# Scan stage: carrying each state's last column between chunks, split between VectorE for the straight states and ScalarE for the side states

A Trainium2 kernel in raw Bass, reviewed for correctness before it was run.

## The reference

~~~python
import numpy as np
import jax
import jax.numpy as jnp
def _softmax(x, axis=-1):
    return jax.nn.softmax(x, axis=axis)
def _gelu(x):
    return jax.nn.gelu(x, approximate=True)
def _silu(x):
    return jax.nn.silu(x)
def _sigmoid(x):
    return jax.nn.sigmoid(x)
def _layernorm(x, axis=-1, eps=1e-05):
    m = jnp.mean(x, axis=axis, keepdims=True)
    v = jnp.var(x, axis=axis, keepdims=True)
    return (x - m) / jnp.sqrt(v + eps)
def _scatter_add(tgt, idx, src, axis=0):
    return tgt.at[idx].add(src)
def _segment_sum(src, seg, n):
    return jax.ops.segment_sum(src, seg, n)
kernel_name = 'mk_adaln_d1_jaxref_r2_f5b9ad'
def setup_inputs(seed: int=0):
    np.random.seed(seed)
    _w = jnp.asarray
    def _L0_attn_setup():
        import jax, jax.numpy as jnp
        import numpy as np
        from jax import lax
        D_MODEL = 512
        D_STATE = 16
        D_CONV = 4
        EXPAND = 2
        D_INNER = EXPAND * D_MODEL
        DT_RANK = (D_MODEL + 15) // 16
        BATCH = 1
        SEQ = 1024
        def _mamba(x, win, wconv, bconv, wx, wdt, bdt, Alog, Dp, wout):
            xz = x @ win.T
            u, z = jnp.split(xz, 2, axis=-1)
            uc = jnp.transpose(u, (0, 2, 1))
            uc = jnp.pad(uc, ((0, 0), (0, 0), (D_CONV - 1, 0)))
            uc = lax.conv_general_dilated(uc, wconv, window_strides=(1,), padding='VALID', feature_group_count=D_INNER, dimension_numbers=('NCH', 'OIH', 'NCH'))
            u = jax.nn.silu(jnp.transpose(uc, (0, 2, 1)) + bconv)
            dbc = u @ wx.T
            dt = dbc[..., :DT_RANK]
            Bm = dbc[..., DT_RANK:DT_RANK + D_STATE]
            Cm = dbc[..., DT_RANK + D_STATE:]
            delta = jax.nn.softplus(dt @ wdt.T + bdt)
            A = -jnp.exp(Alog)
            dA = jnp.exp(delta[..., None] * A)
            dBu = (delta * u)[..., None] * Bm[:, :, None, :]
            def step(h, t):
                dA_t, dBu_t, C_t = t
                h = dA_t * h + dBu_t
                return (h, jnp.einsum('bdn,bn->bd', h, C_t))
            h0 = jnp.zeros((x.shape[0], D_INNER, D_STATE), x.dtype)
            _, ys = lax.scan(step, h0, (jnp.swapaxes(dA, 0, 1), jnp.swapaxes(dBu, 0, 1), jnp.swapaxes(Cm, 0, 1)))
            y = jnp.swapaxes(ys, 0, 1) + u * Dp
            y = y * jax.nn.silu(z)
            return y @ wout.T
        key = jax.random.key(seed)
        ks = jax.random.split(key, 24)
        def p(k, shape, scale=0.02):
            return jax.random.normal(k, shape, dtype=jnp.float32) * scale
        inp = {'x': jax.random.normal(ks[0], (BATCH, SEQ, D_MODEL), dtype=jnp.float32)}
        for i, s in enumerate(['f', 'b']):
            o = 1 + i * 9
            inp[f'win_{s}'] = p(ks[o], (2 * D_INNER, D_MODEL))
            inp[f'wconv_{s}'] = p(ks[o + 1], (D_INNER, 1, D_CONV), 0.1)
            inp[f'bconv_{s}'] = p(ks[o + 2], (D_INNER,), 0.1)
            inp[f'wx_{s}'] = p(ks[o + 3], (DT_RANK + 2 * D_STATE, D_INNER))
            inp[f'wdt_{s}'] = p(ks[o + 4], (D_INNER, DT_RANK), 0.1)
            inp[f'bdt_{s}'] = p(ks[o + 5], (D_INNER,), 0.1)
            inp[f'Alog_{s}'] = jnp.log(jnp.tile(jnp.arange(1, D_STATE + 1, dtype=jnp.float32), (D_INNER, 1)))
            inp[f'Dp_{s}'] = jnp.ones((D_INNER,), dtype=jnp.float32)
            inp[f'wout_{s}'] = p(ks[o + 6], (D_MODEL, D_INNER))
        inp['wproj'] = p(ks[20], (D_MODEL, 2 * D_MODEL))
        inp['bproj'] = jnp.zeros((D_MODEL,), dtype=jnp.float32)
        return inp
    _L0_attn_in = _L0_attn_setup()
    def _L0_ffn_setup():
        import jax, jax.numpy as jnp
        import numpy as np
        BLOCK_SIZE = 32
        FP6_E2M3_MAX = 7.5
        def _build_fp6_e2m3_grid():
            vals = set()
            for bits in range(64):
                s = bits >> 5 & 1
                e = bits >> 3 & 3
                m = bits & 7
                v = m / 8.0 if e == 0 else (1.0 + m / 8.0) * 2.0 ** (e - 1)
                vals.add(-v if s else v)
            return np.array(sorted(vals), dtype=np.float32)
        _GRID = jnp.asarray(_build_fp6_e2m3_grid())
        def _nearest_on_grid(x, grid):
            idx = jnp.clip(jnp.searchsorted(grid, x), 0, grid.shape[0] - 1)
            idx_lo = jnp.maximum(idx - 1, 0)
            v_hi = grid[idx]
            v_lo = grid[idx_lo]
            return jnp.where(jnp.abs(x - v_lo) <= jnp.abs(x - v_hi), v_lo, v_hi)
        def _mx_quantize(t, eps=1e-30):
            rows, K = t.shape
            blocks = t.reshape(rows, K // BLOCK_SIZE, BLOCK_SIZE)
            scales = jnp.maximum(jnp.max(jnp.abs(blocks), axis=-1) / FP6_E2M3_MAX, eps)
            q = _nearest_on_grid(blocks / scales[..., None], _GRID)
            return (q, scales)
        key = jax.random.key(seed)
        k1, k2, k3 = jax.random.split(key, 3)
        x = jax.random.normal(k1, (8, 4096, 512), dtype=jnp.float32)
        weight = jax.random.normal(k2, (512, 512), dtype=jnp.float32) * 0.02
        bias = jax.random.normal(k3, (512,), dtype=jnp.float32) * 0.02
        return {'x': x, 'weight': weight, 'bias': bias}
    _L0_ffn_in = _L0_ffn_setup()
    _L0_c = _w((lambda *s: np.random.randn(*s).astype(np.float32) * 0.05)(2, 512))
    _L0_wmod = _w((lambda *s: np.random.randn(*s).astype(np.float32) * 0.05)(512, 6 * 512) * 512 ** (-0.5))
    _d = {'L0_attn_x': _L0_attn_in['x'], 'L0_attn_win_f': _L0_attn_in['win_f'], 'L0_attn_wconv_f': _L0_attn_in['wconv_f'], 'L0_attn_bconv_f': _L0_attn_in['bconv_f'], 'L0_attn_wx_f': _L0_attn_in['wx_f'], 'L0_attn_wdt_f': _L0_attn_in['wdt_f'], 'L0_attn_bdt_f': _L0_attn_in['bdt_f'], 'L0_attn_Alog_f': _L0_attn_in['Alog_f'], 'L0_attn_Dp_f': _L0_attn_in['Dp_f'], 'L0_attn_wout_f': _L0_attn_in['wout_f'], 'L0_attn_win_b': _L0_attn_in['win_b'], 'L0_attn_wconv_b': _L0_attn_in['wconv_b'], 'L0_attn_bconv_b': _L0_attn_in['bconv_b'], 'L0_attn_wx_b': _L0_attn_in['wx_b'], 'L0_attn_wdt_b': _L0_attn_in['wdt_b'], 'L0_attn_bdt_b': _L0_attn_in['bdt_b'], 'L0_attn_Alog_b': _L0_attn_in['Alog_b'], 'L0_attn_Dp_b': _L0_attn_in['Dp_b'], 'L0_attn_wout_b': _L0_attn_in['wout_b'], 'L0_attn_wproj': _L0_attn_in['wproj'], 'L0_attn_bproj': _L0_attn_in['bproj'], 'L0_ffn_weight': _L0_ffn_in['weight'], 'L0_ffn_bias': _L0_ffn_in['bias'], 'L0_c': _L0_c, 'L0_wmod': _L0_wmod}
    _x0 = _d['L0_attn_x']
    _d['L0_attn_x'] = jax.random.normal(jax.random.fold_in(jax.random.key(seed), 1), (2, 4096, 512), dtype=_x0.dtype)
    del _x0
    return _d
def reference(L0_attn_x, L0_attn_win_f, L0_attn_wconv_f, L0_attn_bconv_f, L0_attn_wx_f, L0_attn_wdt_f, L0_attn_bdt_f, L0_attn_Alog_f, L0_attn_Dp_f, L0_attn_wout_f, L0_attn_win_b, L0_attn_wconv_b, L0_attn_bconv_b, L0_attn_wx_b, L0_attn_wdt_b, L0_attn_bdt_b, L0_attn_Alog_b, L0_attn_Dp_b, L0_attn_wout_b, L0_attn_wproj, L0_attn_bproj, L0_ffn_weight, L0_ffn_bias, L0_c, L0_wmod):
    def _L0_attn_ref(x, win_f, wconv_f, bconv_f, wx_f, wdt_f, bdt_f, Alog_f, Dp_f, wout_f, win_b, wconv_b, bconv_b, wx_b, wdt_b, bdt_b, Alog_b, Dp_b, wout_b, wproj, bproj):
        import jax, jax.numpy as jnp
        import numpy as np
        from jax import lax
        D_MODEL = 512
        D_STATE = 16
        D_CONV = 4
        EXPAND = 2
        D_INNER = EXPAND * D_MODEL
        DT_RANK = (D_MODEL + 15) // 16
        BATCH = 1
        SEQ = 1024
        def _mamba(x, win, wconv, bconv, wx, wdt, bdt, Alog, Dp, wout):
            xz = x @ win.T
            u, z = jnp.split(xz, 2, axis=-1)
            uc = jnp.transpose(u, (0, 2, 1))
            uc = jnp.pad(uc, ((0, 0), (0, 0), (D_CONV - 1, 0)))
            uc = lax.conv_general_dilated(uc, wconv, window_strides=(1,), padding='VALID', feature_group_count=D_INNER, dimension_numbers=('NCH', 'OIH', 'NCH'))
            u = jax.nn.silu(jnp.transpose(uc, (0, 2, 1)) + bconv)
            dbc = u @ wx.T
            dt = dbc[..., :DT_RANK]
            Bm = dbc[..., DT_RANK:DT_RANK + D_STATE]
            Cm = dbc[..., DT_RANK + D_STATE:]
            delta = jax.nn.softplus(dt @ wdt.T + bdt)
            A = -jnp.exp(Alog)
            dA = jnp.exp(delta[..., None] * A)
            dBu = (delta * u)[..., None] * Bm[:, :, None, :]
            def step(h, t):
                dA_t, dBu_t, C_t = t
                h = dA_t * h + dBu_t
                return (h, jnp.einsum('bdn,bn->bd', h, C_t))
            h0 = jnp.zeros((x.shape[0], D_INNER, D_STATE), x.dtype)
            _, ys = lax.scan(step, h0, (jnp.swapaxes(dA, 0, 1), jnp.swapaxes(dBu, 0, 1), jnp.swapaxes(Cm, 0, 1)))
            y = jnp.swapaxes(ys, 0, 1) + u * Dp
            y = y * jax.nn.silu(z)
            return y @ wout.T
        fwd = _mamba(x, win_f, wconv_f, bconv_f, wx_f, wdt_f, bdt_f, Alog_f, Dp_f, wout_f)
        bwd = jnp.flip(_mamba(jnp.flip(x, axis=1), win_b, wconv_b, bconv_b, wx_b, wdt_b, bdt_b, Alog_b, Dp_b, wout_b), axis=1)
        return jnp.concatenate([fwd, bwd], axis=-1) @ wproj.T + bproj
    def _L0_ffn_ref(x, weight, bias):
        import jax, jax.numpy as jnp
        import numpy as np
        BLOCK_SIZE = 32
        FP6_E2M3_MAX = 7.5
        def _build_fp6_e2m3_grid():
            vals = set()
            for bits in range(64):
                s = bits >> 5 & 1
                e = bits >> 3 & 3
                m = bits & 7
                v = m / 8.0 if e == 0 else (1.0 + m / 8.0) * 2.0 ** (e - 1)
                vals.add(-v if s else v)
            return np.array(sorted(vals), dtype=np.float32)
        _GRID = jnp.asarray(_build_fp6_e2m3_grid())
        def _nearest_on_grid(x, grid):
            idx = jnp.clip(jnp.searchsorted(grid, x), 0, grid.shape[0] - 1)
            idx_lo = jnp.maximum(idx - 1, 0)
            v_hi = grid[idx]
            v_lo = grid[idx_lo]
            return jnp.where(jnp.abs(x - v_lo) <= jnp.abs(x - v_hi), v_lo, v_hi)
        def _mx_quantize(t, eps=1e-30):
            rows, K = t.shape
            blocks = t.reshape(rows, K // BLOCK_SIZE, BLOCK_SIZE)
            scales = jnp.maximum(jnp.max(jnp.abs(blocks), axis=-1) / FP6_E2M3_MAX, eps)
            q = _nearest_on_grid(blocks / scales[..., None], _GRID)
            return (q, scales)
        batch_shape = x.shape[:-1]
        in_features = x.shape[-1]
        x2 = x.astype(jnp.float32).reshape(-1, in_features)
        w2 = weight.astype(jnp.float32)
        xq, xs = _mx_quantize(x2)
        wq, ws = _mx_quantize(w2)
        xd = (xq * xs[..., None]).reshape(x2.shape)
        wd = (wq * ws[..., None]).reshape(w2.shape)
        out = xd @ wd.T + bias
        return out.reshape(*batch_shape, -1)
    x = L0_attn_x
    mod = (_silu(L0_c) @ L0_wmod).reshape(L0_c.shape[0], 6, 1, -1)
    sa, ca, ga, sb, cb, gb = (mod[:, 0], mod[:, 1], mod[:, 2], mod[:, 3], mod[:, 4], mod[:, 5])
    ga = (2 * (ga >= 0) - 1) * jnp.maximum(jnp.abs(ga), 0.25)
    gb = (2 * (gb >= 0) - 1) * jnp.maximum(jnp.abs(gb), 0.25)
    h = _layernorm(x, axis=-1) * (1 + ca) + sa
    x = x + ga * _L0_attn_ref(h, L0_attn_win_f, L0_attn_wconv_f, L0_attn_bconv_f, L0_attn_wx_f, L0_attn_wdt_f, L0_attn_bdt_f, L0_attn_Alog_f, L0_attn_Dp_f, L0_attn_wout_f, L0_attn_win_b, L0_attn_wconv_b, L0_attn_bconv_b, L0_attn_wx_b, L0_attn_wdt_b, L0_attn_bdt_b, L0_attn_Alog_b, L0_attn_Dp_b, L0_attn_wout_b, L0_attn_wproj, L0_attn_bproj)
    h = _layernorm(x, axis=-1) * (1 + cb) + sb
    x = x + gb * _L0_ffn_ref(h, L0_ffn_weight, L0_ffn_bias)
    return x
_drawn_inputs = setup_inputs
def setup_inputs(seed=0):
    import zlib
    import numpy as np
    out = dict(_drawn_inputs(seed))
    spreads = {'L0_attn_Dp_f': (1.0, 0.2), 'L0_attn_Dp_b': (1.0, 0.2), 'L0_attn_bproj': (0.0, 0.1)}
    factors = {}
    for name, (base, spread) in spreads.items():
        noise = np.random.default_rng([zlib.crc32(name.encode()), seed]).standard_normal(out[name].shape)
        drawn = base * np.exp(spread * noise) if base else spread * noise
        out[name] = jnp.asarray(drawn.astype(out[name].dtype))
    for name, factor in factors.items():
        out[name] = (out[name] * factor).astype(out[name].dtype)
    return out
~~~

## The kernel before

This version failed with a data race:

~~~text
RaceCondition: Single-core race (core 0)
WRITE(scans) without proper synchronization with prior op READ(scans) which is Activation instruction #78, but this WRITE is only synchronized with Activation instructions through #74.
Prior Instruction I-16078 : ACT TensorCopy wait:S[hC_made]>=5 out=[dt.float32@state_set:[[128, 128], [1, 1]]] in=[dt.float32@scans_set+511:[[2048, 128], [1, 1]]]  update:S[state_saved]++1
Current Instruction I-16080 : ACT Activation wait:S[hC_made]>=5 out=[dt.float32@scans_set:[[2048, 128], [1, 512]]] in=[dt.float32@delta_set:[[1024, 128], [1, 512]], 0, dt.float32@A_set+4:[[256, 128], [1, 1]], 0] func=ActivationFunctionType.Exp  update:S[dA_made]++1
~~~

Parts that the change does not touch are left out, as marked.

~~~python
import concourse.bass as bass
from concourse import mybir
from contextlib import ExitStack
ACT = mybir.ActivationFunctionType
ALU = mybir.AluOpType
AX = mybir.AxisListType
EXP_LN = "natural_log_exp_and_others"
SILU = "silu_and_others"
f32 = mybir.dt.float32
u32 = mybir.dt.uint32
f8 = mybir.dt.float8e4
P = 128
D = 512
DI = 1024
N = 16
TAPS = 4
RANK = 32
L = 4096
NB = 2
ROWS = NB * L
T = 512
TT = T // P
KD = D // P
MT = DI // P
NQ = N // 2
POS = MT * NQ
CH_DIR = ROWS // T
CHUNKS = 2 * CH_DIR
CH_SEQ = L // T
HALO = TAPS - 1
W_U = T + HALO
BLK = 32
NBLK = D // BLK
FP6_MAX = 7.5
EPS = 1e-5
GRID = 64.0
TURNED = (1, 5, 9)
ASIDE = (3, 4, 7, 11)
LATE = 3
SIDE = tuple(sorted(TURNED + ASIDE))
STRAIGHT = [n for n in range(N) if n not in SIDE]
NS, NA, NT = len(STRAIGHT), len(ASIDE), len(TURNED)
PLACES = 4
JOINS = {n: min(n // 2 + LATE, NQ - 1) for n in ASIDE}
HC, HR = 4, NA
AHEAD = 6
GROUP = 32
NG = P // GROUP
assert MT * NS % HC == 0 and SIDE[-1] + PLACES < N
GENERAL = [
    ("D1", (0,), 0), ("Z0", (1, 2), 1), ("O0", (2, 2, 3, 3, 4, 4, 5, 5), 0), ("O1", (6, 6, 7, 7, 9, 9, 10, 10), 0),
    ("D2", (7,), 1), ("Z1", (9, 10), 1), ("O2", (11, 11, 12, 12, 13, 13, 14, 14), 0), ("D3", (15,), 1),
    ("O3", (15, 15, 17, 17, 18, 18, 19, 19), 0), ("Z2", (17, 18), 1), ("U0", (20, 20), 1), ("U1", (21, 21), 0),
    ("D4", (23,), 1), ("C0", (24,), 0), ("Z3", (25, 26), 1), ("U2", (26, 26), 0), ("C1", (28,), 0),
    ("U3", (28, 29), 1), ("C2", (31,), 0), ("D5", (31,), 1), ("U4", (33, 33), 0), ("Z4", (33, 34), 1), ("C3", (35,), 0),
    ("U5", (36, 36), 1), ("C4", (38,), 0), ("D6", (39,), 1), ("Z5", (40, 41), 0), ("U6", (41, 41), 1), ("C5", (43,), 0),
    ("U7", (43, 43), 1), ("C6", (45,), 0), ("D7", (47,), 1), ("C7", (48,), 0), ("Z6", (49, 50), 1),
    ("X", (50, 51, 53, 54), 0), ("K", (56,), 1), ("D0", (56,), 0), ("Z7", (58, 59), 0), ("H0", (58,), 1),
    ("H1", (60,), 1), ("H2", (61,), 0), ("H3", (62,), 1),
]
OWN_BANK = 2
PER_TILE = [(f"Y{(j - 1) % MT}", (j * NQ,), OWN_BANK) for j in range(MT)]
PER_TILE += [(f"T{j * N + n}", (j * NQ + n // 2 + 1,), OWN_BANK) for j in range(MT) for n in TURNED]
FIRST = {kind: k for k, kind in enumerate("YDZT")}
SCHEDULE = sorted(GENERAL + PER_TILE, key=lambda entry: (entry[1][0], FIRST.get(entry[0][0], len(FIRST))))
EV = len(SCHEDULE)
AT = {name: at for name, at, bank in SCHEDULE}
BANK = {name: bank for name, at, bank in SCHEDULE}
BY_END = [name for name, at, bank in sorted(SCHEDULE, key=lambda entry: entry[1][-1])]
NUM = {name: e for e, name in enumerate(BY_END)}
LAST = {}
for e, (name, at, bank) in enumerate(SCHEDULE):
    earlier = [other for other, _, b in SCHEDULE[:e] if b == bank]
    LAST[name] = (earlier[-1], False) if earlier else ([other for other, _, b in SCHEDULE if b == bank][-1], True)
MIDWAY = [f"Z{j}" for j in range(MT)] + [f"T{j * N + TURNED[-1]}" for j in range(MT)]
TAKE = {name: at[-1] + (2 if name[0] in "ZTUCDXK" else 1) for name, at, bank in SCHEDULE}
assert all(TAKE[name] <= POS - 1 for name in TAKE)
BY_ACT = [name for name in sorted(AT, key=lambda name: (TAKE[name], name not in MIDWAY, NUM[name])) if name[0] != "Y"]
EVA = len(BY_ACT)
NUM_ACT = {name: e for e, name in enumerate(BY_ACT)}
GATED = {7: (("Z", 0),), 15: (("Z", 1),), 23: (("Z", 2),), 31: (("C", 0), ("Z", 3)), 39: (("C", 2), ("Z", 4)),
         47: (("C", 4), ("Z", 5)), 52: (("C", 6), ("Z", 6)), 63: (("Z", 7),)}
assert all(TAKE[f"{kind}{m + (kind == 'C')}"] < p + (kind == "Z") and (kind == "C" or p // NQ == m) for p in GATED for kind, m in GATED[p])
assert sorted(m for p in GATED for kind, m in GATED[p] if kind == "C") == list(range(0, MT, 2))
assert sorted(m for p in GATED for kind, m in GATED[p] if kind == "Z") == list(range(MT))
PROLOGUE = (["H0", "H1", "H2", "H3", "U0", "U1", "U2", "C0", "U3", "C1", "U4", "C2", "U5", "C3", "U6", "C4", "U7", "C5",
             "C6", "C7", "X", "K", "D0", "H0'", "H1'", "H2'", "H3'"])
PRO = len(PROLOGUE)
PRO_NUM = {name: e for e, name in enumerate(PROLOGUE)}
assert all(LAST[name][0][0] != "Y" for name in LAST if LAST[name][1])
RING = 2
NORM_POS = 54
C_SCALE, C_SHIFT, C_KEEP, C_ROWS = 0, KD, 2 * KD, 2 * KD + 1
MODC = C_ROWS + 2 * TT
XR, XS = ROWS // P, ROWS // P // 2
def setup_stage(nc, io, dram):
    with ExitStack() as ctx:
        sb = lambda name, shape, dt=f32: ctx.enter_context(nc.sbuf_tensor(name, shape, dt))
        sem = lambda name: ctx.enter_context(nc.semaphore(name))
# ... lines 100 to 115 left out
        pf = ctx.enter_context(nc.psum_tensor("su_pf", [P, CH_DIR, 2 * TT], f32))
        pp = ctx.enter_context(nc.psum_tensor("su_ps", [P, 4, D], f32))
        pm = ctx.enter_context(nc.psum_tensor("su_pm", [P, 3 * KD, NB], f32))
# ... lines 119 to 131 left out
        BY = XR // 8
# ... lines 133 to 302 left out
def scan_stage(nc, io, dram):
    with ExitStack() as ctx:
        sb = lambda name, shape, dt=f32: ctx.enter_context(nc.sbuf_tensor(name, shape, dt))
        ps = lambda name, shape: ctx.enter_context(nc.psum_tensor(name, shape, f32))
        sem = lambda name: ctx.enter_context(nc.semaphore(name))
# ... lines 308 to 323 left out
        delta, du = sb("delta", [P, 2, T]), sb("du", [P, 2, T])
        dBu = sb("dBu", [P, AHEAD, 2, T])
        hC, hR, turned = sb("hC", [P, HC, T]), sb("hR", [P, HR, T]), sb("turned", [P, NT, T])
        CT = sb("CT", [P, 2, TT, N])
        yt = sb("yt", [P, T])
        state = sb("state", [P, MT * N])
        scans = ps("scans", [P, PLACES, T])
        dA = [scans[:, k, :] for k in range(PLACES)]
        yT = ps("yT", [P, T])
        bg = [ps("bg0", [P, T]), ps("bg1", [P, T]), ps("bg2", [P, T])]
# ... lines 334 to 338 left out
        wu_loaded, wt_loaded = ([sem(f"wu_loaded{k}") for k in range(RING)], [sem(f"wt_loaded{k}") for k in range(RING)])
        pre_stored, hist_stored, tapped_loaded = ([sem("pre_stored0"), sem("pre_stored1")], sem("hist_stored"),
                                                  sem("tapped_loaded"))
        wz_loaded, sk_loaded = ([sem(f"wz_loaded{k}") for k in range(2)], [sem(f"sk_loaded{k}") for k in range(2)])
        B_loaded, C_loaded = ([sem(f"B_loaded{q}") for q in range(NQ)], [sem(f"C_loaded{q}") for q in range(NQ)])
        dbc_stored, out_stored = sem("dbc_stored"), [sem("out_stored0"), sem("out_stored1")]
        ln_done = sem("ln_done")
        bg_ready, bg_free = sem("bg_ready"), sem("bg_free")
        cur_loaded, hist_made = sem("cur_loaded"), sem("hist_made")
        u_made, z_made = sem("u_made"), sem("z_made")
        dl_exp, dl_ln, delta_made, du_made = sem("dl_exp"), sem("dl_ln"), sem("delta_made"), sem("du_made")
        dA_made, dBu_made, h_made = sem("dA_made"), sem("dBu_made"), sem("h_made")
        hR_made, hR_used = sem("hR_made"), sem("hR_used")
        hC_made, hC_used, state_saved = sem("hC_made"), sem("hC_used"), sem("state_saved")
        yT_taken, gated = sem("yT_taken"), sem("gated")
        gain_loaded, tapped_too = sem("gain_loaded"), sem("tapped_too")
        block = ctx.enter_context(nc.Block())
        H0, C0, U0, R0, Z0, O0, DU0 = 2 * AHEAD, HC, HC, HR, 1, 16, 1
        ready = lambda i, name: i * EV + (PRO + NUM[name] + 1)
        freed = lambda i, name: i * EVA + (PRO + NUM_ACT[name] + 1)
        straight = lambda g, n: g * NS + (len([k for k in STRAIGHT if k < n]) + C0)
        aside = lambda g, n: g * NA + len([k for k in ASIDE if k < n])
        kept = lambda g, n: g * N + n + 1
        ring = lambda g, q: (g * NQ + q) % AHEAD
        place = lambda n: dA[n % PLACES]
        @block.sync
        def _(sp):
            def load_x(rows, row0):
                for tt in range(TT):
                    sp.dma_start(xin[:, tt, :], io[rows][bass.ds(row0 + tt * P, P), :]).then_inc(x_loaded, 16)
            def load_wu(d, m):
                sp.dma_start(win_u[:, m % RING].rearrange("p k c -> p (k c)"), io["win"][d, m]).then_inc(wu_loaded[m % RING], 16)
            def load_wt(d, m):
                sp.dma_start(wtap[:, m % RING].rearrange("p j c -> p (j c)"),
                             dram["wtap"][d, m]).then_inc(wt_loaded[m % RING], 16)
            def store_pre(par, m):
                sp.dma_start(dram["pre"][par, m][:, HALO:], pre[:, m % 2, :]).then_inc(pre_stored[m % 2], 16)
            def load_tapped(par, m, place=tapped, there=tapped_loaded):
                rows = dram["pre"][par, m].rearrange("(j c) w -> c j w", c=GROUP)
                for k in range(TAPS):
                    sp.dma_start(place[k * GROUP:(k + 1) * GROUP, :, :], rows[:, :, k:k + T]).then_inc(there, 16)
            def store_hist(par):
                sp.dma_start(dram["pre"][par].rearrange("m p w -> p m w")[:, :, 0:HALO], hist[:]).then_inc(hist_stored, 16)
# ... lines 382 to 387 left out
            def load_steps(d):
                sp.dma_start(wdt[:], io["wdtT"][d]).then_inc(wdt_loaded, 16)
                sp.dma_start(bdt[:], io["bdt"][:, d, :]).then_inc(wdt_loaded, 16)
            def load_BC(s, stored, last, turned, d):
                sp.dma_start(dram["bc"][s], dbc[RANK:RANK + 2 * N, :]).then_inc(dbc_stored, 16)
                sp.wait_ge(dbc_stored, stored)
                for q in range(NQ):
                    if last is not None:
                        sp.wait_ge(dBu_made, last * NQ + q + 1)
                    src = dram["bc"][s][2 * q:2 * q + 2, :].rearrange("n t -> (n t)")
                    sp.dma_start(Bb[:, 2 * q:2 * q + 2, :].rearrange("p n t -> p (n t)"),
                                 src.partition_broadcast(P)).then_inc(B_loaded[q], 16)
                    if last is not None:
                        if 2 * q in ASIDE or 2 * q + 1 in ASIDE:
                            sp.wait_ge(hR_used, aside(last, 2 * q + 2) + R0)
                        else:
                            sp.wait_ge(hC_made, straight(last, 2 * q + 2))
                    src = dram["bc"][s][N + 2 * q:N + 2 * q + 2, :].rearrange("n t -> (n t)")
                    sp.dma_start(Cb[:, 2 * q:2 * q + 2, :].rearrange("p n t -> p (n t)"),
# ... lines 407 to 493 left out
            for m in range(MT + 1):
# ... lines 495 to 503 left out
                if before >= 2:
                    sp.wait_ge(bg_ready, PRO_NUM[f"C{before - 2}"] + 1)
                    load_wt(0, before)
                sp.wait_ge(pre_stored[before % 2], (before // 2) * 16 + 16)
                if before % 2:
                    load_tapped(0, before, hC, tapped_too)
# ... lines 510 to 535 left out
            for k in range(2):
                sp.wait_ge(out_stored[k], 32 * (CHUNKS + 1) + O0)
            sp.wait_ge(x_loaded, 16 * TT * (CHUNKS + 2))
            for q in range(NQ):
                sp.wait_ge(B_loaded[q], 16 * (CHUNKS + 1))
                sp.wait_ge(C_loaded[q], 16 * (CHUNKS + 1))
            for k in range(RING):
                for loaded in (wu_loaded, wt_loaded):
                    sp.wait_ge(loaded[k], 16 * len(range(k, MT, RING)) * (CHUNKS + 1))
            for k in range(2):
                sp.wait_ge(wz_loaded[k], 64 * CHUNKS + 16 * (1 - k))
# ... lines 547 to 558 left out
        @block.gpsimd
        def _(pool):
            pool.memset(ident[:], 0.0).then_inc(consts_made, 1)
            pool.wait_ge(consts_made, 1)
            pool.affine_select(out=ident[:], in_=ident[:], compare_op=ALU.not_equal, fill=1.0, base=0,
                               pattern=[[-1, P]], channel_multiplier=1)
            pool.memset(state[:], 0.0)
            pool.memset(hist[:], 0.0)
            pool.memset(u[:, 1], 0.0)
            pool.memset(turned[:], 0.0)
            pool.memset(dbc[:], 0.0)
            pool.memset(z[:], 0.0).then_inc(consts_made, 1)
            for started, count in ((h_made, H0), (hC_made, C0), (hC_used, U0), (hR_used, R0),
                                   (z_made, Z0), (hist_made, 1), (dA_made, DU0)):
                pool.sem_inc(started, count)
            def steps(g, m, s, made):
                pool.wait_ge(dl_ln, g + 1)
                pool.tensor_tensor(delta[:, m % 2, :], sp_a[:], sp_r[:], ALU.add).then_inc(delta_made, 1)
                pool.wait_ge(delta_made, g + 1)
                if m == 0:
                    pool.wait_ge(u_made, made)
                pool.tensor_tensor(du[:, m % 2, :], delta[:, m % 2, :], u[:, s, m, :], ALU.mult).then_inc(du_made, 1)
            steps(0, 0, 0, MT)
            for i in range(CHUNKS):
                s = i % 2
                for j in range(MT):
                    g = i * MT + j
                    pool.wait_ge(du_made, g + 1)
                    for q in range(NQ):
                        p = j * NQ + q
                        pool.wait_ge(h_made, g * N + 2 * (q + 1 - AHEAD) + H0)
                        before, pair = divmod(g * NQ + q - AHEAD, NQ)
                        for n in (2 * pair, 2 * pair + 1):
                            if before >= 0 and n in SIDE:
                                pool.wait_ge(state_saved, kept(before, n))
                            if before >= 0 and n in ASIDE:
                                pool.wait_ge(hR_made, aside(before, n) + 1)
                            if before >= 0 and n in TURNED:
                                pool.wait_ge(bg_ready, ready(before // MT, f"T{before % MT * N + n}"))
                        if j == 0:
                            pool.wait_ge(B_loaded[q], i * 16 + 16)
                        pool.tensor_tensor(dBu[:, ring(g, q)], Bb[:, 2 * q:2 * q + 2, :],
                                           du[:, j % 2, :].unsqueeze(1).broadcast_to([P, 2, T]),
                                           ALU.mult).then_inc(dBu_made, 1)
                        for n in ASIDE:
                            if q == JOINS[n]:
                                k = ASIDE.index(n)
                                pool.wait_ge(h_made, g * N + n + 1 + H0)
                                pool.wait_ge(hR_used, aside(g, n) + 1)
                                if j == 0:
                                    pool.wait_ge(C_loaded[n // 2], i * 16 + 16)
                                pool.tensor_tensor(hR[:, k, :], dBu[:, ring(g, n // 2), n % 2, :], Cb[:, n, :], ALU.mult).then_inc(hR_made, 1)
                        if q == 6:
                            m, ms = (j + 1, s) if j + 1 < MT else (0, 1 - s)
                            pool.wait_ge(dA_made, g * N + DU0)
                            pool.wait_ge(dBu_made, g * NQ + 1)
                            steps(g + 1, m, ms, i * MT + 2 * MT)
        @block.scalar
        def _(act):
# ... lines 618 to 633 left out
            def take_u(made, bank, c, m, stored):
                act.wait_ge(bg_ready, made)
                if m < 2 and c > 0:
                    act.wait_ge(out_stored[m], c * 32 + O0)
                act.wait_ge(hist_stored, stored)
                if c > 0 or m >= 2:
                    act.wait_ge(pre_stored[m % 2], c * 64 + (m // 2) * 16)
                act.mul(hist[:, m, :], bank[:, T - HALO:T], cur[:, C_KEEP:C_KEEP + 1]).then_inc(hist_made, 1)
                act.copy(pre[:, m % 2, :], bank[:]).then_inc(bg_free, 1)
            def take_conv(made, bank, m, s):
                act.wait_ge(bg_ready, made)
                act.activation(u[:, s, m, :], bank[:], ACT.Identity, bias=bconv[:, m:m + 1]).then_inc(bg_free, 1)
            def silu_u(taken, m, count, s):
                act.wait_ge(bg_free, taken)
                both = u[:, s, m:m + count, :].rearrange("p m t -> p (m t)")
                act.activation(both, both, ACT.Silu).then_inc(u_made, count)
            def take_z(made, bank, g):
                act.wait_ge(bg_ready, made)
                act.wait_ge(gated, g + 1)
                act.copy(z[:], bank[:]).then_inc(bg_free, 1)
            def silu_z(taken):
                act.wait_ge(bg_free, taken)
                act.activation(z[:], z[:], ACT.Silu).then_inc(z_made, 1)
            def take_dbc(made, bank):
                act.wait_ge(bg_ready, made)
                act.copy(dbc[0:RANK + 2 * N, :], bank[0:RANK + 2 * N, :]).then_inc(bg_free, 1)
            def take_CT(made, bank, slot):
                act.wait_ge(bg_ready, made)
                rows = bank[:].rearrange("p (t n) -> p t n", t=TT)
                act.copy(CT[:, slot], rows[:, :, RANK + N:RANK + 2 * N]).then_inc(bg_free, 1)
            def take_turned(made, bank, n, s):
                act.wait_ge(bg_ready, made)
# ... lines 666 to 676 left out
            def take_yT(g, last_read):
                act.wait_ge(hC_used, straight(g + 1, 0))
                act.wait_ge(bg_ready, last_read)
                act.copy(yt[:], yT[:]).then_inc(yT_taken, 1)
            def normalize(c, tt, table):
                if tt == 0:
                    act.wait_ge(x_loaded, c * (16 * TT) + 16 * TT)
                act.activation(xin[:, tt, :], xin[:, tt, :], ACT.Identity, scale=table[:, C_ROWS + tt:C_ROWS + tt + 1],
                               bias=table[:, C_ROWS + TT + tt:C_ROWS + TT + tt + 1]).then_inc(ln_done, 1)
            def step_dA(g, i, j, n):
                before, tile = (n - PLACES, g) if n >= PLACES else (n - PLACES + N, g - 1)
                if before in STRAIGHT:
                    act.wait_ge(hC_made, straight(tile, before + 1))
                else:
                    act.wait_ge(h_made, tile * N + before + 1 + H0)
                act.activation(place(n)[:], delta[:, j % 2, :], ACT.Exp,
                               scale=A[:, i % 2, j * N + n:j * N + n + 1]).then_inc(dA_made, 1)
            def keep_state(g, n):
                if n < 0:
                    g, n = g - 1, n + N
                if g < 0:
                    return
                c = g % MT * N + n
                if n in SIDE:
                    act.wait_ge(h_made, g * N + n + 1 + H0)
                    last = dBu[:, ring(g, n // 2), n % 2, T - 1:T]
                else:
                    act.wait_ge(hC_made, straight(g, n + 1))
                    last = place(n)[:, T - 1:T]
                act.copy(state[:, c:c + 1], last).then_inc(state_saved, 1)
            nc.scalar.preload_act_table_set(EXP_LN)
            act.wait_ge(consts_made, 2)
            act.wait_ge(cleared, 1)
            act.wait_ge(modt_loaded, 16)
            for tt in range(TT):
                normalize(0, tt, modt[:, 0, :])
            act.wait_ge(cur_loaded, 16)
            act.wait_ge(bconv_loaded, 16)
            for e, name in enumerate(PROLOGUE):
                bank, k = bg[e % 2], int(name[1:2] or 0)
                if name[0] == "H" and e < KD:
                    take_hT(e + 1, bank, k, 0, modt[:, 0, :])
                elif name[0] == "H":
# ... lines 720 to 730 left out
                elif name == "K":
                    take_CT(e + 1, bank, 0)
                else:
                    act.wait_ge(wdt_loaded, 32)
                    take_step(e + 1, bank, 0, 0)
# ... lines 736 to 739 left out
            act.wait_ge(bg_free, PRO)
            for i in range(CHUNKS):
                s = i % 2
                bank = lambda name: bg[BANK[name]]
                act.wait_ge(bg_free, freed(i - 1, "K"))
                act.wait_ge(A_loaded[s], i // 2 * 16 + 16)
                for j in range(MT):
                    g = i * MT + j
                    m, ms = (j + 1, s) if j + 1 < MT else (0, 1 - s)
                    act.wait_ge(delta_made, g + 1)
                    for q in range(NQ):
                        p = j * NQ + q
                        keep_state(g, 2 * q - PLACES)
                        step_dA(g, i, j, 2 * q)
                        if q == 1:
                            take_yT(g - 1, ready(i - 1, "Y6") if j == 0 else ready(i, f"Y{(j - 2) % MT}"))
                        if p == TAKE[f"D{m}"] + 1:
                            step_exp(freed(i, f"D{m}"))
                        if p == TAKE[f"D{m}"] + 2:
                            step_ln(g + 1)
                        for name in BY_ACT:
                            if p == TAKE[name] and name == f"Z{j}":
                                take_z(ready(i, name), bank(name), g)
                            elif p == TAKE[name] and name in MIDWAY:
                                take_turned(ready(i, name), bank(name), TURNED[-1], s)
                        keep_state(g, 2 * q + 1 - PLACES)
                        step_dA(g, i, j, 2 * q + 1)
                        if p in GATED:
                            nc.scalar.preload_act_table_set(SILU)
                            for kind, k in GATED[p]:
                                if kind == "C":
                                    silu_u(freed(i, f"C{k + 1}"), k, 2, 1 - s)
                                else:
                                    silu_z(freed(i, f"Z{k}"))
                            nc.scalar.preload_act_table_set(EXP_LN)
                        if p == 12:
                            act.wait_ge(cur_loaded, i * 16 + 32)
                        for name in BY_ACT:
                            kind, k = name[0], int(name[1:] or 0)
                            if p != TAKE[name] or name in MIDWAY:
                                continue
                            if kind == "D":
# ... lines 782 to 784 left out
                            if kind == "O":
                                if k == 0:
                                    act.wait_ge(gain_loaded, i * 16 + 16)
                                take_out(ready(i, name), bank(name), i, k, i * 32 + (k // 2) * 16 + O0)
                            if kind == "U":
                                take_u(ready(i, name), bank(name), i + 1, k, i * 16 + 48)
# ... lines 791 to 811 left out
        def _(pe):
            def bank_free(i, name):
                before, earlier = LAST[name]
                c = i - 1 if earlier else i
                if before[0] == "Y":
                    pe.wait_ge(gated, c * MT + (int(before[1:]) + 2 if before != "Y7" else 1))
                else:
                    pe.wait_ge(bg_free, freed(c, before))
            def bank_free_before(e):
                if e >= 2:
# ... lines 822 to 838 left out
            def convolve(bank, c, m):
# ... lines 840 to 842 left out
                if c == 0:
                    pe.wait_ge(tapped_too if m % 2 else tapped_loaded, (m // 2 + 1) * (16 * TAPS))
                    place = hC if m % 2 else tapped
                else:
# ... lines 847 to 871 left out
            def transpose_state(bank, g, n):
                pe.wait_ge(h_made, g * N + n + 1 + H0)
                for tt in range(TT):
                    ins = nc.tensor.matmul(bank[:, tt * P:(tt + 1) * P], dBu[:, ring(g, n // 2), n % 2, tt * P:(tt + 1) * P],
# ... lines 876 to 967 left out
            for i in range(CHUNKS):
                s = i % 2
                for j in range(MT):
                    g = i * MT + j
                    for q in range(NQ):
                        background(i, s, j * NQ + q)
                        if q == 0:
                            pe.wait_ge(yT_taken, g + 1)
                        for n in ASIDE:
                            if q == JOINS[n]:
                                pe.wait_ge(hR_made, aside(g, n + 1))
                                add_state(hR[:, ASIDE.index(n), :], False).then_inc(hR_used, 1)
                        for n in (2 * q, 2 * q + 1):
                            if n in STRAIGHT:
                                pe.wait_ge(hC_made, straight(g, n + 1))
                                add_state(hC[:, (j * NS + STRAIGHT.index(n)) % HC, :], n == 0).then_inc(hC_used, 1)
            pe.wait_ge(bg_free, EVA * CHUNKS + PRO)
            turn_back(bg[OWN_BANK], MT * CHUNKS - 1, MT - 1, 1, 64 * CHUNKS + 16, EVA * CHUNKS + PRO)
# ... lines 986 to 990 left out
        def _(dve):
            def gate(made, bank, g, m, s):
                dve.wait_ge(bg_ready, made)
                dve.wait_ge(z_made, g + 1 + Z0)
                nc.vector.tensor_tensor(u[:, s, m, :], bank[:], z[:], ALU.mult).then_inc(gated, 1)
            nc.vector.memset(yT[:], 0.0).then_inc(cleared, 1)
            dve.wait_ge(consts_made, 2)
            for i in range(CHUNKS):
                s = i % 2
                for j in range(MT):
                    g = i * MT + j
                    if i % CH_SEQ:
                        dve.wait_ge(state_saved, kept(g - MT, N - 1))
                    for q in range(NQ):
                        p = j * NQ + q
                        dve.wait_ge(dBu_made, g * NQ + q + 1)
                        for k in range(2):
                            n = 2 * q + k
                            c = j * N + n
                            dve.wait_ge(dA_made, g * N + n + 1 + DU0)
                            to = dBu[:, ring(g, q), k, :] if n in SIDE else place(n)[:]
                            nc.vector.tensor_tensor_scan(to, place(n)[:], dBu[:, ring(g, q), k, :],
                                                         state[:, c:c + 1] if i % CH_SEQ else 0.0, ALU.mult, ALU.add).then_inc(h_made, 1)
                        if q == 1:
                            name = f"Y{(j - 1) % MT}"
                            gate(ready(i, name), bg[OWN_BANK], g - 1, (j - 1) % MT, s if j else 1 - s)
                        pair = (2 * q, 2 * q + 1)
                        own = [n for n in pair if n in STRAIGHT]
                        for n in own:
                            c = j * N + n
                            dve.wait_ge(h_made, g * N + n + 1 + H0)
                            bank = place(n)
                            dve.wait_ge(hC_used, straight(g, n) - C0 + 1)
                            if j == 0 and n == own[0]:
                                dve.wait_ge(C_loaded[q], i * 16 + 16)
                            nc.vector.tensor_tensor(hC[:, (j * NS + STRAIGHT.index(n)) % HC, :], bank[:],
                                                    Cb[:, n, :], ALU.mult).then_inc(hC_made, 1)
                            if n == pair[0]:
                                dve.wait_ge(h_made, g * N + n + 2 + H0)
            gate(EV * CHUNKS + PRO + 1, bg[OWN_BANK], MT * CHUNKS - 1, MT - 1, 1)
def final_stage(nc, io, dram, out):
    PAIRS = ROWS // (2 * P)
    HALF = PAIRS // NB
    SLOTS = 4
    with ExitStack() as ctx:
        sb = lambda name, shape, dt=f32: ctx.enter_context(nc.sbuf_tensor(name, shape, dt))
        ps = lambda name, shape: ctx.enter_context(nc.psum_tensor(name, shape, f32))
        sem = lambda name: ctx.enter_context(nc.semaphore(name))
        ident = sb("f_ident", [P, P])
        cT, cB = sb("f_cT", [P, KD, NB]), sb("f_cB", [P, NB, KD, P])
        wmod, row = sb("f_wmod", [P, KD, 3 * D]), sb("f_row", [P, D])
        SC, SH, GB, GBB = range(4)
# ... lines 1043 to 1056 left out
        per = ps("f_per", [P, 3, 4 * NBLK])
        amax, own, rscale = per[:, 0, :], per[:, 1, :], per[:, 2, :]
        consts_made, small, wmod_loaded, w_in = sem("f_consts"), sem("f_small"), sem("f_wmodl"), sem("f_win")
        silu_made, cB_made, mod_mm, mod_taken = sem("f_silu"), sem("f_cB_made"), sem("f_mod_mm"), sem("f_mod_taken")
# ... lines 1061 to 1065 left out
        bn_made, stats_made, log_made, rstd_made = sem("f_bn"), sem("f_stats"), sem("f_log"), sem("f_rstd_made")
        negated, nb_made, nrm_made, scaled, h_made = (sem("f_negated"), sem("f_nb_made"), sem("f_nrm_made"),
                                                      sem("f_scaled"), sem("f_h_made"))
        amax_made, scale_made, rscale_made, ratio_made = (sem("f_amax_made"), sem("f_scale_made"), sem("f_rscale_made"),
# ... lines 1070 to 1125 left out
        def _(pool):
# ... lines 1127 to 1134 left out
            def modulate(r, a, b):
                pool.wait_ge(nrm_made, r + 1)
                pool.tensor_tensor(nrm[:, a % 2], nrm[:, a % 2], by_row(b, SC), ALU.mult).then_inc(scaled, 1)
                pool.wait_ge(scaled, r + 1)
                pool.tensor_tensor(nrm[:, a % 2], nrm[:, a % 2], by_row(b, SH), ALU.add).then_inc(h_made, 1)
            def add_bias(r, a, b):
                pool.wait_ge(nrm_made, r + 1)
# ... lines 1142 to 1159 left out
        def _(act):
# ... lines 1161 to 1189 left out
            def turn(r, a):
                s = a % SLOTS
                act.wait_ge(loaded[s], loads_to(r, a))
                wait_past(act, both_made, r - 1)
                act.copy(turned[:, a % 2], pb[:, s, :, ::-1]).then_inc(turned_made, 1)
            def step(r, a, batch):
                if exists(r + 3):
# ... lines 1197 to 1205 left out
                for t in range(2):
                    act.wait_ge(xdT_mm, 2 * r + (t + 1))
                    wait_past(act, ffn_mm, 2 * r - 1 + t)
                    act.copy(xdT[:, t].rearrange("p k c -> p (k c)"), pt[:, t, :]).then_inc(xdT_made, 1)
            for r in range(3):
                turn(r, r)
# ... lines 1212 to 1274 left out
        def _(dve):
# ... lines 1276 to 1285 left out
            nc.vector.tensor_scalar(wscale, amax[:, 0:nw], GRID / FP6_MAX, GRID * 1e-30, ALU.mult, ALU.max)
            then_wait(nc.vector.tensor_scalar(own[:, 0:nw], amax[:, 0:nw], GRID / FP6_MAX, GRID * 1e-30, ALU.mult, ALU.max))
            then_wait(nc.vector.reciprocal(rscale[:, 0:nw], own[:, 0:nw]))
            nc.vector.tensor_tensor(blocks(ratio[:]), blocks(wflat), per_block(rscale[:, 0:nw], nw), ALU.mult).then_inc(w_ratio, 1)
            dve.wait_ge(w_grid, 1)
# ... lines 1291 to 1343 left out
            def divide(r, a):
                src, n = nrm[:, a % 2].rearrange("p t n -> p (t n)"), 2 * NBLK
                dve.wait_ge(h_made, r + 1)
                wait_past(dve, scale_made, r)
                nc.vector.tensor_reduce(amax[:, 0:n], blocks(src), AX.X, ALU.max,
# ... lines 1349 to 1352 left out
                dve.wait_ge(own_made, r + 1)
                nc.vector.reciprocal(rscale[:, 0:n], own[:, 0:n]).then_inc(rscale_made, 1)
                wait_past(dve, xd_made, r - 1)
                nc.vector.tensor_scalar(scale[:, a % 2, 0:n], amax[:, 0:n], GRID / FP6_MAX, GRID * 1e-30, ALU.mult,
# ... lines 1357 to 1369 left out
def program(nc, io, out):
    dram = {
        "comb": nc.dram_tensor("comb_scratch", (2, P, MT * D), f32).ap(),
        "wtap": nc.dram_tensor("wtap_scratch", (2, MT, P, NG * GROUP), f32).ap(),
        "pre": nc.dram_tensor("pre_scratch", (2, MT, P, W_U), f32).ap(),
        "skip": nc.dram_tensor("skip_scratch", (2, MT, P, P), f32).ap(),
        "modt": nc.dram_tensor("mod_scratch", (P, CHUNKS + 2, MODC), f32).ap(),
        "gain": nc.dram_tensor("gain_scratch", (P, CHUNKS, 2 * KD), f32).ap(),
        "A": nc.dram_tensor("A_scratch", (P, 2, MT * N), f32).ap(),
        "bc": nc.dram_tensor("bc_scratch", (2, 2 * N, T), f32).ap(),
        "part": nc.dram_tensor("part_scratch", ((CHUNKS + 1) * KD, P, T), f32).ap(),
# ... lines 1381 to 1384 left out
def kernel(**inputs):
# ... lines 1386 to 1414 left out
    for name, v in layouts.items():
        arrays[f"in_{name}"] = np.ascontiguousarray(v)
        io[name] = nc.dram_tensor(f"in_{name}", v.shape, mybir.dt.from_np(v.dtype), kind="ExternalInput").ap()
    out = nc.dram_tensor("out_rows", (ROWS, D), f32, kind="ExternalOutput").ap()
# ... lines 1419 to 1422 left out
~~~

## The change

The scan state that passes from chunk to chunk is now saved where it is cheapest to order. For straight states, VectorE copies the last column out of the PSUM place itself, with one copy per pair and a two-column copy where both states of a pair are straight. ScalarE keeps saving only the side states, out of the SBUF ring. The saves get separate counters, `state_saved` and `side_saved`, so ScalarE no longer reads the PSUM places that it later overwrites with the next decay factors.

~~~diff
--- before.py
+++ after.py
@@ -42,12 +42,13 @@
 NS, NA, NT = len(STRAIGHT), len(ASIDE), len(TURNED)
 PLACES = 4
 JOINS = {n: min(n // 2 + LATE, NQ - 1) for n in ASIDE}
 HC, HR = 4, NA
+KEPT_BEHIND = 4
 AHEAD = 6
 GROUP = 32
 NG = P // GROUP
-assert MT * NS % HC == 0 and SIDE[-1] + PLACES < N
+assert MT * NS % HC == 0 and SIDE[-1] + KEPT_BEHIND < N
 GENERAL = [
     ("D1", (0,), 0), ("Z0", (1, 2), 1), ("O0", (2, 2, 3, 3, 4, 4, 5, 5), 0), ("O1", (6, 6, 7, 7, 9, 9, 10, 10), 0),
     ("D2", (7,), 1), ("Z1", (9, 10), 1), ("O2", (11, 11, 12, 12, 13, 13, 14, 14), 0), ("D3", (15,), 1),
     ("O3", (15, 15, 17, 17, 18, 18, 19, 19), 0), ("Z2", (17, 18), 1), ("U0", (20, 20), 1), ("U1", (21, 21), 0),
@@ -347,20 +348,22 @@
         cur_loaded, hist_made = sem("cur_loaded"), sem("hist_made")
         u_made, z_made = sem("u_made"), sem("z_made")
         dl_exp, dl_ln, delta_made, du_made = sem("dl_exp"), sem("dl_ln"), sem("delta_made"), sem("du_made")
         dA_made, dBu_made, h_made = sem("dA_made"), sem("dBu_made"), sem("h_made")
-        hR_made, hR_used = sem("hR_made"), sem("hR_used")
+        hR_made, hR_used, side_saved = sem("hR_made"), sem("hR_used"), sem("side_saved")
         hC_made, hC_used, state_saved = sem("hC_made"), sem("hC_used"), sem("state_saved")
         yT_taken, gated = sem("yT_taken"), sem("gated")
         gain_loaded, tapped_too = sem("gain_loaded"), sem("tapped_too")
         block = ctx.enter_context(nc.Block())
-        H0, C0, U0, R0, Z0, O0, DU0 = 2 * AHEAD, HC, HC, HR, 1, 16, 1
+        H0, C0, U0, R0, S0, Z0, O0, DU0 = 2 * AHEAD, HC, HC, HR, 2, 1, 16, 1
         ready = lambda i, name: i * EV + (PRO + NUM[name] + 1)
         freed = lambda i, name: i * EVA + (PRO + NUM_ACT[name] + 1)
         straight = lambda g, n: g * NS + (len([k for k in STRAIGHT if k < n]) + C0)
         aside = lambda g, n: g * NA + len([k for k in ASIDE if k < n])
-        kept = lambda g, n: g * N + n + 1
+        side = lambda g, n: g * len(SIDE) + len([k for k in SIDE if k < n])
         ring = lambda g, q: (g * NQ + q) % AHEAD
+        KEEPING = [q for q in range(NQ) if 2 * q in STRAIGHT or 2 * q + 1 in STRAIGHT]
+        kept = lambda g, q: g * len(KEEPING) + len([k for k in KEEPING if k < q])
         place = lambda n: dA[n % PLACES]
         @block.sync
         def _(sp):
             def load_x(rows, row0):
@@ -567,9 +570,9 @@
             pool.memset(u[:, 1], 0.0)
             pool.memset(turned[:], 0.0)
             pool.memset(dbc[:], 0.0)
             pool.memset(z[:], 0.0).then_inc(consts_made, 1)
-            for started, count in ((h_made, H0), (hC_made, C0), (hC_used, U0), (hR_used, R0),
+            for started, count in ((h_made, H0), (hC_made, C0), (hC_used, U0), (hR_used, R0), (state_saved, S0),
                                    (z_made, Z0), (hist_made, 1), (dA_made, DU0)):
                 pool.sem_inc(started, count)
             def steps(g, m, s, made):
                 pool.wait_ge(dl_ln, g + 1)
@@ -589,9 +592,9 @@
                         pool.wait_ge(h_made, g * N + 2 * (q + 1 - AHEAD) + H0)
                         before, pair = divmod(g * NQ + q - AHEAD, NQ)
                         for n in (2 * pair, 2 * pair + 1):
                             if before >= 0 and n in SIDE:
-                                pool.wait_ge(state_saved, kept(before, n))
+                                pool.wait_ge(side_saved, side(before, n) + 1)
                             if before >= 0 and n in ASIDE:
                                 pool.wait_ge(hR_made, aside(before, n) + 1)
                             if before >= 0 and n in TURNED:
                                 pool.wait_ge(bg_ready, ready(before // MT, f"T{before % MT * N + n}"))
@@ -686,25 +689,18 @@
             def step_dA(g, i, j, n):
                 before, tile = (n - PLACES, g) if n >= PLACES else (n - PLACES + N, g - 1)
                 if before in STRAIGHT:
                     act.wait_ge(hC_made, straight(tile, before + 1))
+                    if before % 2 == 0 and before + 1 in STRAIGHT:
+                        act.wait_ge(state_saved, kept(tile, before // 2 + 1) + S0)
                 else:
                     act.wait_ge(h_made, tile * N + before + 1 + H0)
                 act.activation(place(n)[:], delta[:, j % 2, :], ACT.Exp,
                                scale=A[:, i % 2, j * N + n:j * N + n + 1]).then_inc(dA_made, 1)
-            def keep_state(g, n):
-                if n < 0:
-                    g, n = g - 1, n + N
-                if g < 0:
-                    return
-                c = g % MT * N + n
+            def keep_state(g, j, n):
                 if n in SIDE:
                     act.wait_ge(h_made, g * N + n + 1 + H0)
-                    last = dBu[:, ring(g, n // 2), n % 2, T - 1:T]
-                else:
-                    act.wait_ge(hC_made, straight(g, n + 1))
-                    last = place(n)[:, T - 1:T]
-                act.copy(state[:, c:c + 1], last).then_inc(state_saved, 1)
+                    act.copy(state[:, j * N + n:j * N + n + 1], dBu[:, ring(g, n // 2), n % 2, T - 1:T]).then_inc(side_saved, 1)
             nc.scalar.preload_act_table_set(EXP_LN)
             act.wait_ge(consts_made, 2)
             act.wait_ge(cleared, 1)
             act.wait_ge(modt_loaded, 16)
@@ -748,10 +744,10 @@
                     m, ms = (j + 1, s) if j + 1 < MT else (0, 1 - s)
                     act.wait_ge(delta_made, g + 1)
                     for q in range(NQ):
                         p = j * NQ + q
-                        keep_state(g, 2 * q - PLACES)
                         step_dA(g, i, j, 2 * q)
+                        keep_state(g, j, 2 * q - KEPT_BEHIND)
                         if q == 1:
                             take_yT(g - 1, ready(i - 1, "Y6") if j == 0 else ready(i, f"Y{(j - 2) % MT}"))
                         if p == TAKE[f"D{m}"] + 1:
                             step_exp(freed(i, f"D{m}"))
@@ -761,10 +757,10 @@
                             if p == TAKE[name] and name == f"Z{j}":
                                 take_z(ready(i, name), bank(name), g)
                             elif p == TAKE[name] and name in MIDWAY:
                                 take_turned(ready(i, name), bank(name), TURNED[-1], s)
-                        keep_state(g, 2 * q + 1 - PLACES)
                         step_dA(g, i, j, 2 * q + 1)
+                        keep_state(g, j, 2 * q + 1 - KEPT_BEHIND)
                         if p in GATED:
                             nc.scalar.preload_act_table_set(SILU)
                             for kind, k in GATED[p]:
                                 if kind == "C":
@@ -999,11 +995,12 @@
                 s = i % 2
                 for j in range(MT):
                     g = i * MT + j
                     if i % CH_SEQ:
-                        dve.wait_ge(state_saved, kept(g - MT, N - 1))
+                        dve.wait_ge(side_saved, side(g - MT + 1, 0))
                     for q in range(NQ):
                         p = j * NQ + q
+                        dve.wait_ge(state_saved, kept(g, q) + S0)
                         dve.wait_ge(dBu_made, g * NQ + q + 1)
                         for k in range(2):
                             n = 2 * q + k
                             c = j * N + n
@@ -1019,15 +1016,20 @@
                         for n in own:
                             c = j * N + n
                             dve.wait_ge(h_made, g * N + n + 1 + H0)
                             bank = place(n)
+                            if len(own) == 1:
+                                nc.vector.tensor_copy(state[:, c:c + 1], bank[:, T - 1:T]).then_inc(state_saved, 1)
                             dve.wait_ge(hC_used, straight(g, n) - C0 + 1)
                             if j == 0 and n == own[0]:
                                 dve.wait_ge(C_loaded[q], i * 16 + 16)
                             nc.vector.tensor_tensor(hC[:, (j * NS + STRAIGHT.index(n)) % HC, :], bank[:],
                                                     Cb[:, n, :], ALU.mult).then_inc(hC_made, 1)
                             if n == pair[0]:
                                 dve.wait_ge(h_made, g * N + n + 2 + H0)
+                            if n == pair[0] and len(own) == 2:
+                                nc.vector.tensor_copy(state[:, c:c + 2],
+                                                      scans[:, n % PLACES:n % PLACES + 2, T - 1]).then_inc(state_saved, 1)
             gate(EV * CHUNKS + PRO + 1, bg[OWN_BANK], MT * CHUNKS - 1, MT - 1, 1)
 def final_stage(nc, io, dram, out):
     PAIRS = ROWS // (2 * P)
     HALF = PAIRS // NB
~~~

## The check

The check is the build for the chip, then a run in the instruction-level simulator with its race detector on. The run must end, and the outputs must be finite and agree with the reference within bounds. The ways it can end:

A. it passes
B. a data race: two accesses to the same memory (SBUF, PSUM or DRAM) that nothing orders, a PSUM bank conflict among them
C. a semaphore race: a wait that different increments can meet, or an increment or clear that is not ordered with a wait and can change what the wait sees
D. deadlock or hang: instructions wait on each other for ever, whether the build finds the cycle, the simulator stops, or the run times out
E. NaN or inf turns up in an output or on the way
F. wrong values: finite, but they differ from the reference by more than the check allows
G. a read of memory that was never written or still holds another tile's data, or an access out of bounds
H. the build refuses the kernel: no space, an operand or instruction that the hardware rules do not allow, or a check of the builder such as low-precision accumulation
I. the chip stops the program with an error

## The review, before the run

Constants: `SIDE` = (1,3,4,5,7,9,11) and `STRAIGHT` = (0,2,6,8,10,12,13,14,15). Pairs 0, 1, 3, 4 and 5 hold one straight state, always the even one. Pair 2 holds none, and pairs 6 and 7 hold two. `KEEPING` therefore has 7 entries.

**`scans` places (the old race).** ScalarE no longer reads `scans`. It still writes `place(n)` in `step_dA`, and VectorE reads that place in the scan, the save and the product.
- Single straight state: the save is issued before the product that raises `hC_made`. The wait `hC_made >= straight(tile, before + 1)` therefore covers the save, given that the detector counts an engine "through" an instruction, as its message does.
- Double pair: the save of 12/13 comes after the product of 12 and before the product of 13. `before = 13` is covered by `hC_made`. `before = 12` needs the added wait, which is `kept(tile, 7) + S0` = 7·tile + 6 + 2. The save of pair 6 is the sixth of its tile, so the count matches. For 14 it is 7·tile + 7 + 2, the seventh.
- Side states use only `h_made`, and only the scan reads their place.
- The next VectorE scan over a place is behind `dA_made`, and also behind `state_saved >= kept(g, q) + S0`.

**First tile.** With `tile = -1` the waits are 1 and 2, and the pool adds `S0 = 2`. VectorE waits for 2 before its first save, so a save cannot stand in for the pool's increment.

**`state`, straight columns.** The scan reads `state[:, c:c+1]` and the save rewrites it after `h_made >= g*N+n+1+H0`. The two-column save comes after the wait for `n+2`. The read one chunk later is behind the per-pair `state_saved` wait. The write-after-write across chunks is ordered by the same wait, including chunks where `i % CH_SEQ` is 0. The pool's `memset(state)` is covered by `consts_made >= 2`.

**`state`, side columns.** `keep_state` is called with n from -4 to 11, so all seven side states are saved in each tile, in order. Negative n is not in `SIDE`. VectorE waits `side(g - MT + 1, 0)` = 7·(g-7), which is every save through tile g-8. Where `i % CH_SEQ` is 0, successive ScalarE writes are still ordered. The pool waits on `side_saved` before refilling the ring, and the chain runs on through `dBu_made`, the scan and `h_made`.

**`dBu` ring.** The pool waits `side(before, n) + 1` before reuse. The older waits on `hR_made`, `bg_ready` and `h_made` remain.

**Deadlock.** VectorE's `state_saved` waits concern only its own earlier instructions. ScalarE's new wait needs scan 13 or 15 of the previous tile, whose `dA` it issued earlier. Pair q's side saves happen at ScalarE position q+2, and the pool needs them only at pair q+6. Moving `keep_state` after `step_dA` adds no cycle: `step_dA(2q)` needs nothing later than the pair of state 2q-4, two pairs back.

**Shapes and rules.** `scans[:, n % PLACES:n % PLACES + 2, T - 1]` is [128, 2] with a step of one bank, against `state[:, c:c+2]`. It reads places 0–1 for n=12 and 2–3 for n=14, and never wraps. The Trainium skill's PSUM page reports fp32 VectorE reads that step into the next bank as working. ScalarE may write the other two places meanwhile, which are different banks. Total PSUM stays at 8 banks (4 + 1 + 3). No SBUF is added, only one semaphore.

**Numerics.** The same fp32 column T-1 is saved, before ScalarE can overwrite it. Sequence and direction starts still use 0.0.

**Least trust.** The two-column save at pairs 6 and 7 deserves the least, because one place is released by `state_saved` and the other by `hC_made`. The numbers close. The remaining risk is that the previous version stopped in its first tile, so later parts of the kernel, some of them not shown, were not exercised by that run.

Chances: A 78%, B 9%, C 3%, D 3%, E 0.5%, F 3%, G 1%, H 2%, I 0.5%.

Forecast: A

## The result

The version passed the check. It also gave the right result on a Trainium2 chip.

## Why

**What the earlier run settles.** The old race is between two ScalarE instructions on the first place of `scans`. The write has `A_set+4` and `hC_made>=5`. Since `straight(0, 1)` is 1 + 4 = 5, it is `step_dA` for state 4 of tile 0, which takes the place of state 0. The read of `scans_set+511` just before it is the save of state 0. Both waited for the same `hC_made` value, and the write did not wait for `state_saved`. The message counts ScalarE as synchronized only through #74, so the detector does not accept program order as an ordering between these two ScalarE instructions. In the new version ScalarE reads no place, so this pair no longer exists.

**Single straight states (0, 2, 6, 8, 10).** VectorE issues `nc.vector.tensor_copy(state[:, c:c+1], bank[:, T - 1:T])` before the product that raises `hC_made`. ScalarE already waits for that product before it writes the place again, so the same wait covers the save. If the save stood after the product, `hC_made` would no longer cover it (not run).

**Double pairs (12/13, 14/15).** The two-column save stands after the product of the even state and before that of the odd one. For the odd place `hC_made` is enough. For the even place it is not, and `act.wait_ge(state_saved, kept(tile, before // 2 + 1) + S0)` closes the gap. `KEEPING` has seven pairs, with pair 2 missing. The values are 7·tile + 6 + 2 for state 12 and 7·tile + 7 + 2 for state 14, and the saves of pairs 6 and 7 are the sixth and seventh of the tile. Without that line ScalarE could overwrite the even place during the save (not run).

**The save after the scan.** The two-column copy follows `dve.wait_ge(h_made, g * N + n + 2 + H0)`, so scan n+1 has finished. The Trainium skill's VectorE page warns that a copy of the tail of a tile the previous VectorE instruction just wrote can read stale data. Column `T - 1` is exactly such a tail. Directly above this wait the product of state n would still stand between, and one such instruction removed the stale read in that page's measurement, but no wait would order scan n+1 before the save (not run).

**Two writers of `state`.** ScalarE writes the columns of `SIDE`, whose largest is 11. VectorE writes the others, and its two-column writes start at 12 and 14, so the columns never overlap. For side columns, `dve.wait_ge(side_saved, side(g - MT + 1, 0))` is 7·(g − 7), all side saves through tile g − 8, which is the same j one chunk earlier. For straight columns, `kept(g, q) + S0` covers all VectorE saves before pair q. Each rewrite waits for the scan that reads the column, through `h_made`.

**The ring.** ScalarE reads column `T - 1` of `dBu` after `h_made`. The pool refills the slot six pairs later, after `side_saved` reaches `side(before, n) + 1`. `keep_state` is called with n from −4 to 11, so all seven side states are saved in each tile. The changed assert, `SIDE[-1] + KEPT_BEHIND < N`, is 11 + 4 < 16.

**No cycle.** ScalarE's `step_dA` for state 0 of a tile stands after its `step_dA` for state 13 of the tile before. The VectorE save it waits for needs product 12, which the `hC_made` wait already required, and scan 13, whose factor ScalarE issued earlier.

**What is not settled.** The pass is for all changes together. No run leaves out the added `state_saved` wait, `S0` or the per-pair VectorE wait, so none shows that each is needed.

## On a chip

The check counts a PSUM bank conflict as a data race and found none; the simulator pass alone still leaves open whether VectorE and ScalarE ever meet in one PSUM bank and quadrant on silicon, which the Trainium skill's PSUM page says raises an error and mostly gives colliding readers wrong data. It also leaves open how the two-column read, which steps from one bank into the next, behaves; the SBUF page of the same skill reports such fp32 VectorE reads as measured. The reported right result on a Trainium2 chip gives no sign of trouble at either point.

## The review in hindsight

The forecast was right. The step that decided it was treating the two kinds of pair apart: "the save is issued before the product that raises `hC_made`" for single states, and for double pairs "`before = 12` needs the added wait", with 7·tile + 6 + 2 counted against the sixth save of the tile. That is where the release of a place could have been one instruction short.

It also stated its assumption openly, that the detector counts an engine through an instruction, and took it from the wording of the earlier message. The pass agrees with that reading.

One sentence is slightly too wide: "VectorE's `state_saved` waits concern only its own earlier instructions". The first of them, for the value 2, waits for the pool's `sem_inc` of `S0`. The pool issues it before the loop, after a wait only on its own `consts_made`, so the conclusion stands. The review also credits the two-bank read to the PSUM page; the SBUF page is the one that reports it.

## What to carry to other kernels

When a read moves to another engine to cure a race, find the signal that releases the buffer to its next writer and check whether the read stands before or after it in that engine's order. If it stands after, that signal does not cover it, and the writer must wait for a later one, such as a counter of the read's own; such a count must skip the trips that make no save. The detector also asks for a wait or an explicit drain between a read and a later write of the same memory by two ScalarE instructions, as the earlier race here shows. On VectorE, put a wait between a scan and a copy of its last column, since program order alone does not make a same-engine read-after-write safe there.
